# Hand-off of the first three expert blocks to the scatter-add: scaling, send order and the start of the Pool loop

A Trainium2 kernel in raw Bass, reviewed for correctness before it was run.

## The reference

~~~python
import numpy as np
import jax
import jax.numpy as jnp
def _softmax(x, axis=-1):
    return jax.nn.softmax(x, axis=axis)
def _gelu(x):
    return jax.nn.gelu(x, approximate=True)
def _silu(x):
    return jax.nn.silu(x)
def _sigmoid(x):
    return jax.nn.sigmoid(x)
def _layernorm(x, axis=-1, eps=1e-05):
    m = jnp.mean(x, axis=axis, keepdims=True)
    v = jnp.var(x, axis=axis, keepdims=True)
    return (x - m) / jnp.sqrt(v + eps)
def _scatter_add(tgt, idx, src, axis=0):
    return tgt.at[idx].add(src)
def _segment_sum(src, seg, n):
    return jax.ops.segment_sum(src, seg, n)
kernel_name = 'mk_flamingo_gated_d1_seqx_r4_21e41c'
def setup_inputs(seed: int=0):
    np.random.seed(seed)
    _w = jnp.asarray
    def _rec_inputs():
        import jax
        import jax.numpy as jnp
        _rk = jax.random.key(seed)
        x = -0.0005207 + 1.001 * jax.random.normal(jax.random.fold_in(_rk, 1), (8, 256, 512), jnp.float32)
        _lenS = 256 - jax.random.randint(jax.random.fold_in(_rk, 7), (8,), 0, max(1, 256 // 4) + 1, jnp.int32)
        _lenS2 = 256 - jax.random.randint(jax.random.fold_in(_rk, 8), (8,), 0, max(1, 256 // 4) + 1, jnp.int32)
        _ctx_2048P = jax.random.normal(jax.random.fold_in(_rk, 11), (8, 16, 512), jnp.float32)
        _ctx_2048c = jax.random.dirichlet(jax.random.fold_in(_rk, 511), 0.3 * jnp.ones((16,), jnp.float32), (8, 256))
        _ctx_2048t = jnp.einsum('bsk,bkd->bsd', _ctx_2048c, _ctx_2048P)
        _ctx_2048t = _ctx_2048t * jax.lax.rsqrt(jnp.mean(jnp.square(_ctx_2048t)) + 1e-12) * 0.953939
        ctx_2048 = -0.000514642 + 1.00011 * (_ctx_2048t + 0.3 * jax.random.normal(jax.random.fold_in(_rk, 611), (8, 256, 512), jnp.float32))
        _g = jax.random.normal(jax.random.fold_in(_rk, 9001), (2, 1), jnp.float32)
        _g = jnp.sign(_g) * jnp.maximum(jnp.abs(_g), 1.0) + (_g == 0) * 1.0
        g_xattn = _g[0]
        g_ffn = _g[1]
        return (x, ctx_2048, g_xattn, g_ffn)
    x, ctx_2048, g_xattn, g_ffn = _rec_inputs()
    def _L0_xattn_setup():
        import jax, jax.numpy as jnp
        import numpy as np
        from math import sqrt
        key = jax.random.key(seed)
        kq, kk, kv = jax.random.split(key, 3)
        B, D, N = (8, 128, 512)
        Q = jax.random.normal(kq, (B, D, N), dtype=jnp.float32)
        K = jax.random.normal(kk, (B, D, N), dtype=jnp.float32)
        V = jax.random.normal(kv, (B, D, N), dtype=jnp.float32)
        return {'Q': Q, 'K': K, 'V': V}
    _L0_xattn_all = _L0_xattn_setup()
    _L0_xattn_in = {k: v for k, v in _L0_xattn_all.items() if k in ()}
    del _L0_xattn_all
    def _L0_ffn_setup():
        import jax, jax.numpy as jnp
        import numpy as np
        ALPHA = 1.702
        LIMIT = 7.0
        EPS = 1e-05
        TOP_K = 4
        key = jax.random.key(seed)
        ks = jax.random.split(key, 8)
        B, S, H, I, E = (2, 128, 512, 512, 16)
        return {'x': jax.random.normal(ks[0], (B, S, H), jnp.float32), 'norm_w': jnp.ones((H,), jnp.float32), 'gate_w': jax.random.normal(ks[1], (E, H), jnp.float32) * 0.02, 'gate_b': jax.random.normal(ks[2], (E,), jnp.float32) * 0.02, 'w1': jax.random.normal(ks[3], (E, 2 * I, H), jnp.float32) * 0.02, 'b1': jax.random.normal(ks[4], (E, 2 * I), jnp.float32) * 0.02, 'w2': jax.random.normal(ks[5], (E, H, I), jnp.float32) * 0.02, 'b2': jax.random.normal(ks[6], (E, H), jnp.float32) * 0.02}
    _L0_ffn_all = _L0_ffn_setup()
    _L0_ffn_in = {k: v for k, v in _L0_ffn_all.items() if k in ('norm_w', 'gate_w', 'gate_b', 'w1', 'b1', 'w2', 'b2')}
    del _L0_ffn_all
    return {'x': x, 'ctx_2048': ctx_2048, 'g_xattn': g_xattn, 'g_ffn': g_ffn, 'L0_ffn_norm_w': _L0_ffn_in['norm_w'], 'L0_ffn_gate_w': _L0_ffn_in['gate_w'], 'L0_ffn_gate_b': _L0_ffn_in['gate_b'], 'L0_ffn_w1': _L0_ffn_in['w1'], 'L0_ffn_b1': _L0_ffn_in['b1'], 'L0_ffn_w2': _L0_ffn_in['w2'], 'L0_ffn_b2': _L0_ffn_in['b2']}
def reference(x, ctx_2048, g_xattn, g_ffn, L0_ffn_norm_w, L0_ffn_gate_w, L0_ffn_gate_b, L0_ffn_w1, L0_ffn_b1, L0_ffn_w2, L0_ffn_b2):
    import jax
    import jax.numpy as jnp
    def _L0_xattn_ref(Q, K, V):
        import jax, jax.numpy as jnp
        import numpy as np
        from math import sqrt
        dk = Q.shape[1]
        x = jnp.einsum('bdn,bdm->bnm', Q, K) / sqrt(dk)
        score = jax.nn.sigmoid(x)
        out = jnp.einsum('bvn,bnm->bvm', V, score)
        return out
    def _L0_ffn_ref(x, norm_w, gate_w, gate_b, w1, b1, w2, b2):
        import jax, jax.numpy as jnp
        import numpy as np
        ALPHA = 1.702
        LIMIT = 7.0
        EPS = 1e-05
        TOP_K = 4
        B, S, H = x.shape
        M = B * S
        E = gate_w.shape[0]
        xf = x.reshape(M, H)
        t = xf * jax.lax.rsqrt(jnp.mean(xf * xf, axis=-1, keepdims=True) + EPS) * norm_w
        logits = t @ gate_w.T + gate_b
        vals, idx = jax.lax.top_k(logits, TOP_K)
        gates_k = jax.nn.softmax(vals, axis=-1)
        G = jnp.zeros((M, E), x.dtype).at[jnp.arange(M)[:, None], idx].set(gates_k)
        h = jnp.einsum('mh,eoh->emo', t, w1) + b1[:, None, :]
        a = jnp.minimum(h[..., ::2], LIMIT)
        b = jnp.clip(h[..., 1::2], -LIMIT, LIMIT)
        act = a * jax.nn.sigmoid(ALPHA * a) * (b + 1.0)
        y = jnp.einsum('emi,edi->emd', act, w2) + b2[:, None, :]
        delta = jnp.einsum('me,emd->md', G, y)
        return x + delta.reshape(B, S, H)
    x = x + jnp.tanh(g_xattn[0]) * _L0_xattn_ref(_layernorm(x, axis=-1), ctx_2048, ctx_2048)
    x = x + jnp.tanh(g_ffn[0]) * _L0_ffn_ref(_layernorm(x, axis=-1), L0_ffn_norm_w, L0_ffn_gate_w, L0_ffn_gate_b, L0_ffn_w1, L0_ffn_b1, L0_ffn_w2, L0_ffn_b2)
    return x
_drawn_inputs = setup_inputs
def setup_inputs(seed=0):
    import zlib
    import numpy as np
    out = dict(_drawn_inputs(seed))
    spreads = {'L0_ffn_norm_w': (1.0, 0.6)}
    factors = {'L0_ffn_gate_w': 8.0,
     'L0_ffn_gate_b': 8.0,
     'L0_ffn_w1': 8.0,
     'L0_ffn_b1': 8.0,
     'L0_ffn_w2': 8.0,
     'L0_ffn_b2': 64.0}
    for name, (base, spread) in spreads.items():
        noise = np.random.default_rng([zlib.crc32(name.encode()), seed]).standard_normal(out[name].shape)
        drawn = base * np.exp(spread * noise) if base else spread * noise
        out[name] = jnp.asarray(drawn.astype(out[name].dtype))
    for name, factor in factors.items():
        out[name] = (out[name] * factor).astype(out[name].dtype)
    return out
~~~

## The kernel before

This version passed the check below.

Parts that the change does not touch are left out, as marked.

~~~python
import math
from contextlib import ExitStack
import concourse.bass as bass
from concourse import mybir
ALU = mybir.AluOpType
ACT = mybir.ActivationFunctionType
AX = mybir.AxisListType
F32 = mybir.dt.float32
F32R = mybir.dt.float32r
I32 = mybir.dt.int32
U32 = mybir.dt.uint32
P = 128
TOPK = 4
EARLY = 3
LIMIT = 7.0
ALPHA = 1.702
SIGMOID_LIMIT = 1.0 / (1.0 + math.exp(-ALPHA * LIMIT))
EPS = 1e-5
DMA = 16
PIECE = 1024
def gated_attention_moe(nc, x, ctx_k, ctx_v, gates_in, norm_w, gate_wt, gate_b, w_cat, b_cat, out):
    T, H = x.shape
    B = ctx_v.shape[0]
    S = T // B
    E = gate_b.shape[0]
    I = H
    J = S // P
    KT = H // P
    WCOLS = w_cat.shape[2]
    W1COLS = KT * 2 * I
    NP1 = W1COLS // PIECE
    NPW = WCOLS // PIECE
    SHARE = NPW // 3
    PER_LOAD = 1
    LOADS = NPW // PER_LOAD
    BPE = T // P
    CAP = E * BPE
    MAXB = T * TOPK // P + E + 6
    MAXG = MAXB + 5
    PAIRS = J * TOPK
    t_rows = nc.dram_tensor("t_rows", [T + 2 * P, H], F32, kind="Internal").ap()
    list_rows = nc.dram_tensor("list_rows", [P * CAP, 2], F32, kind="Internal").ap()
    with ExitStack() as ctx:
        def sb(name, shape, dt=F32, stack=ctx):
            return stack.enter_context(nc.sbuf_tensor(name, shape, dt))
        def sem(name):
            return ctx.enter_context(nc.semaphore(name))
# ... lines 48 to 152 left out
        ps = [ctx.enter_context(nc.psum_tensor(f"bank{i}", [P, 512], F32)) for i in range(8)]
# ... lines 154 to 178 left out
        base_ready, t_ready = sem("base_ready"), sem("t_ready")
        base_out, t_out = sem("base_out"), sem("t_out")
        tt_mm, tt_ready = sem("tt_mm"), sem("tt_ready")
        logit_mm, diff_ready, sig_ready = sem("logit_mm"), sem("diff_ready"), sem("sig_ready")
        logit_read = sem("logit_read")
        chosen_ready, rank_mm, entry_ready = sem("chosen_ready"), sem("rank_mm"), sem("entry_ready")
        carry_ready = sem("carry_ready")
        list_out, list_late, list_in = sem("list_out"), sem("list_late"), sem("list_in")
        first_in, first_more = sem("first_in"), sem("first_more")
        count_mm, col_ready, col_mm, table_ready = sem("count_mm"), sem("col_ready"), sem("col_mm"), sem("table_ready")
        pool_gate = sem("pool_gate")
        raw_in = [sem(f"raw_in{k}") for k in range(LOADS)]
        bias_in = sem("bias_in")
        hi_ready, lo_ready = sem("hi_ready"), sem("lo_ready")
        gathered, second_in, third_in = sem("gathered"), sem("second_in"), sem("third_in")
        xt_mm, xt_hi_ready, xt_ready = sem("xt_mm"), sem("xt_hi_ready"), sem("xt_ready")
        a_mm, b_mm, b_read = sem("a_mm"), sem("b_mm"), sem("b_read")
        a_ready, sg_ready, hid_ready = sem("a_ready"), sem("sg_ready"), sem("hid_ready")
        ht_mm, ht_hi_ready, ht_ready = sem("ht_mm"), sem("ht_hi_ready"), sem("ht_ready")
        y_mm, y_ready, yo_ready = sem("y_mm"), sem("y_ready"), sem("yo_ready")
        gate_set, index_set, added = sem("gate_set"), sem("index_set"), sem("added")
        last_set, yl_ready = sem("last_set"), sem("yl_ready")
        x_v = x.rearrange("(b j p) h -> b p j h", j=J, p=P)
        k_v = ctx_k.rearrange("(b j p) h -> b p j h", j=J, p=P)
        v_v = ctx_v.rearrange("b (n p) s -> b p n s", p=P)
        out_v = out[0:T, :].rearrange("(b j p) h -> b p j h", j=J, p=P)
        t_v = t_rows[0:T, :].rearrange("(b j p) h -> b p j h", j=J, p=P)
        def wait_past(eng, s, value):
            if not isinstance(value, int) or value > 0:
                eng.wait_ge(s, value)
        def entries_of(b):
            own = max(b - (B - 3), 0) if isinstance(b, int) else 0
            return places[own], entries[own]
        def rows_of(g):
            if not isinstance(g, int):
                return xg
            return xg_second if g in (1, 4) else xg_third if g == 2 else xg
        def at(view, b):
            return view[bass.ds(b, 1)].squeeze(0) if not isinstance(b, int) else view[b]
        def last_of(eng, e):
            return eng.snap(eng.value_load(last_block[0:1, e], min_val=0, max_val=MAXB - EARLY) + EARLY)
        def over_experts(eng, block, alone=None):
            def more(e, parity, share, start, end):
                with eng.If(start < end):
                    if alone is None or share == 3:
                        with eng.Fori(start, end) as before:
                            block(e, parity, before + 1, before, False, 3)
                    else:
                        block(e, parity, start + 1, start, False, share)
                        more(e, parity, share + 1, start + 1, end)
                if alone is not None and share < 3:
                    with eng.If(end <= start):
                        for k in range(share, 3):
                            alone(e, parity, k, start)
            def expert(e, parity):
                before = last_of(eng, bass.ds(e - 1, 1))
                end = last_of(eng, bass.ds(e, 1))
                block(e, parity, before + 1, before, True, 0)
                more(e, parity, 1, before + 1, end)
            eng.wait_ge(table_ready, 1)
            more(0, 0, 3, EARLY, last_of(eng, slice(0, 1)))
            with eng.Fori(1, E - 1, 2) as e:
                expert(e, 1)
                expert(e + 1, 0)
            expert(E - 1, (E - 1) % 2)
            return last_of(eng, slice(E - 1, E))
        block_ = ctx.enter_context(nc.Block())
        @block_.sync
        def _(sp):
            def load_raw(e, parts):
                for k in parts:
                    c = slice(k * PER_LOAD * PIECE, (k + 1) * PER_LOAD * PIECE)
                    sp.dma_start(raw[:, c], w_cat[bass.ds(e, 1), :, c].squeeze(0)).then_inc(raw_in[k], DMA)
            def load_bias(e, parity):
                sp.dma_start(bias[:, parity, :], b_cat[bass.ds(e, 1), :].squeeze(0).partition_broadcast(P)
                             ).then_inc(bias_in, DMA)
            for j in range(J):
                sp.dma_start(x_sb[:, 0, j], x_v[0, :, j]).then_inc(x_in if j == J - 1 else x_tile_in, DMA)
            sp.dma_start(k_sb[:], at(k_v, 0)).then_inc(k_in, DMA)
            for dst, src in ((gate_in_sb[:], gates_in.partition_broadcast(P)),
                             (norm_w_bc[:], norm_w.partition_broadcast(P)),
                             (gate_b_bc[:], gate_b.partition_broadcast(P)),
# ... lines 261 to 263 left out
            def load_x(b):
                sp.wait_ge(x_in, DMA * b)
                sp.dma_start(x_sb[:, bass.ds(b % 4, 1)].squeeze(1), at(x_v, b)).then_inc(x_in, DMA)
            def load_k(b):
                sp.wait_ge(s_mm[KT - 1], b)
# ... lines 269 to 272 left out
            def stores(b):
                sp.wait_ge(t_ready, J * (b + 1))
                sp.dma_start(at(t_v, b), t_sb[:]).then_inc(t_out, DMA)
                sp.wait_ge(base_ready, b + 1)
                sp.dma_start(at(out_v, b), base[:]).then_inc(base_out, DMA)
            for i in (1, 2, 3):
                sp.wait_ge(x_in, DMA * i)
# ... lines 280 to 319 left out
            sp.wait_ge(list_late, DMA * PAIRS * 2)
            sp.dma_start(lists[:, 0:CAP, :], list_rows.rearrange("(p c) w -> p c w", p=P)).then_inc(list_in, DMA)
            sp.wait_ge(table_ready, 1)
            def expert_loads(e, parity, last_prev):
                sp.wait_ge(y_ready, last_prev + 1)
                load_bias(e + 1, 1 - parity)
            def raw_loads(e):
                for k in range(LOADS):
                    sp.wait_ge(hi_ready, NPW * (e + 1) + (k + 1) * PER_LOAD)
                    sp.wait_ge(lo_ready, NPW * (e + 1) + (k + 1) * PER_LOAD)
                    load_raw(e + 2, [k])
            raw_loads(0)
# ... lines 332 to 343 left out
        def _(pool):
# ... lines 345 to 354 left out
            def scatter_entries(b, out=list_out):
                pool.wait_ge(entry_ready, b + 1)
                pool.sem_inc(pool_gate, 1)
                place, entry = entries_of(b)
                for j in range(J):
                    for k in range(TOPK):
                        pool.indirect_dma_start(
                            out=list_rows, out_offset=bass.IndirectOffsetOnAxis(
                                ap=place[:, j, k:k + 1].bitcast(U32), axis=0),
                            in_=entry[:, j, k, :], in_offset=None).then_inc(out, DMA)
            pool.wait_ge(pads_out, DMA)
            scatter_entries(0)
            with pool.Fori(1, B - 3) as b:
                scatter_entries(b)
            def column(n):
                return pool.value_load(block_col[0:1, bass.ds(n, 1)], min_val=0, max_val=CAP + 2)
            def gather_early(k, column_of, into, landed):
                pool.tensor_copy(first_idx[:, k:k + 1], column_of).then_inc(pool_own, 1)
                pool.wait_ge(pool_own, k + 1)
                pool.sem_inc(pool_gate, 1)
                pool.indirect_dma_start(
                    out=into[:].bitcast(F32), out_offset=None, in_=t_rows,
                    in_offset=bass.IndirectOffsetOnAxis(ap=first_idx[:, k:k + 1], axis=0)).then_inc(landed, DMA)
            def gather(g):
                c = column(g + 1)
                pool.wait_ge(gathered, DMA * (g - 3))
                pool.sem_inc(pool_gate, 1)
                pool.tensor_copy(gather_idx[:], lists[:, bass.ds(c, 1), 0]).then_inc(pool_own, 1)
                pool.wait_ge(xt_mm, 4 if isinstance(g, int) and g == 5 else g)
                pool.wait_ge(pool_own, g + 1)
                pool.sem_inc(pool_gate, 1)
                pool.indirect_dma_start(
                    out=xg[:].bitcast(F32), out_offset=None, in_=t_rows,
                    in_offset=bass.IndirectOffsetOnAxis(ap=gather_idx[:], axis=0)).then_inc(gathered, DMA)
            def send(n, listed):
                wait_past(pool, added, DMA * (n - 1))
                pool.sem_inc(pool_gate, 1)
                pool.tensor_copy(add_idx[:], listed[:, 0:1]).then_inc(index_set, 1)
                if not isinstance(n, int):
                    pool.wait_ge(gate_set, n)
                    pool.wait_ge(y_ready, n)
                    pool.sem_inc(pool_gate, 1)
                    pool.tensor_scalar(y_out[:], y_sb[:], add_gate[:, 0:1], None, ALU.mult).then_inc(yo_ready, 1)
                pool.wait_ge(index_set, n)
                pool.wait_ge(yo_ready, n)
                pool.sem_inc(pool_gate, 1)
                pool.indirect_dma_start(
                    out=out, out_offset=bass.IndirectOffsetOnAxis(ap=add_idx[:], axis=0),
                    in_=y_out[:], in_offset=None, compute_op=ALU.add).then_inc(added, DMA)
            def add_rows(n):
                listed = lists[:, bass.ds(column(n), 1), :].squeeze(1)
                pool.wait_ge(yo_ready, n - 1)
                pool.sem_inc(pool_gate, 1)
                pool.tensor_copy(add_gate[:], listed[:, 1:2]).then_inc(gate_set, 1)
                send(n, listed)
            pool.wait_ge(first_in, DMA)
            pool.wait_ge(t_out, DMA * (B - 3))
            pool.wait_ge(spare_out, 2 * DMA)
            gather_early(0, first_list[:, 0:1, 0], xg, gathered)
            gather_early(1, first_list[:, 1:2, 0], xg_third, third_in)
            scatter_entries(B - 3)
            pool.wait_ge(first_more, DMA)
            pool.wait_ge(t_out, DMA * (B - 2))
            gather_early(2, first_list[:, 2:3, 0], xg_second, second_in)
            scatter_entries(B - 2, list_late)
            scatter_entries(B - 1, list_late)
            pool.wait_ge(base_out, DMA * B)
            pool.wait_ge(list_in, DMA)
            pool.wait_ge(t_out, DMA * B)
            pool.wait_ge(xt_mm, 2)
            gather_early(3, lists[:, 2:3, 0], xg, gathered)
            send(1, first_list[:, 0, :])
            gather_early(4, lists[:, 3:4, 0], xg_second, second_in)
            pool.wait_ge(table_ready, 1)
            def block(e, parity, g, before, first, share):
                if isinstance(e, int) and e == 0:
                    gather(g + 2)
                    add_rows(before)
                else:
                    add_rows(before)
                    gather(g + 2)
            pool.sem_inc(gate_set, 2)
            gather(5)
            send(2, lists[:, 1, :])
            last = over_experts(pool, block)
            final = lists[:, bass.ds(column(last + 1), 1), :].squeeze(1)
            pool.tensor_copy(last_gate[:], final[:, 1:2]).then_inc(last_set, 1)
            pool.tensor_copy(last_idx[:], final[:, 0:1]).then_inc(last_set, 1)
            add_rows(last)
            pool.wait_ge(last_set, 2)
            pool.wait_ge(yl_ready, 1)
            pool.indirect_dma_start(
                out=out, out_offset=bass.IndirectOffsetOnAxis(ap=last_idx[:], axis=0),
                in_=y_last[:], in_offset=None, compute_op=ALU.add).then_inc(added, DMA)
            pool.wait_ge(added, DMA * (last + 1))
            pool.wait_ge(gathered, DMA * last)
            pool.wait_ge(second_in, 2 * DMA)
            pool.wait_ge(third_in, DMA)
        @block_.scalar
        def _(act):
            def split_hi(e, parity, k):
                c = slice(k * PIECE, (k + 1) * PIECE)
                act.wait_ge(raw_in[k // PER_LOAD], DMA * (e + 1))
                act.activation(w_hi[parity][:, c], raw[:, c], ACT.Copy).then_inc(hi_ready, 1)
            def roots(r):
                act.wait_ge(radicand_ready, r + 1)
                act.activation(root[:], radicand[:], ACT.Sqrt).then_inc(root_ready, 1)
            def x_of(b, j):
                if isinstance(b, int):
                    return x_sb[:, b % 4, j, :]
                return x_sb[:, bass.ds(b % 4, 1), j, :].squeeze(1)
            def q_rows(b):
                act.wait_ge(norm_ready, b + 1)
                wait_past(act, s_mm[KT - 1], b)
                for j in range(J - 1 if isinstance(b, int) and b == 0 else J):
                    ins = act.activation(q[:, j, :], x_of(b, j), ACT.Identity, scale=inverse[:, 0, j:j + 1],
                                         bias=shift[:, 0, j:j + 1])
                ins.then_inc(q_ready, 1)
            def z_rows(b):
                act.wait_ge(norm_ready, b + 3)
                wait_past(act, t_ready, J * b)
                for j in range(J):
                    act.activation(z[:, j, :], x1[:, j, :], ACT.Identity, scale=inverse[:, 1, j:j + 1],
                                   bias=shift[:, 1, j:j + 1]).then_inc(z_ready, 1)
            def base_rows(b):
                wait_past(act, base_out, DMA * b)
                for j in range(J):
                    ins = act.activation(base[:, j, :], x1[:, j, :], ACT.Identity, scale=base_scale[:, j:j + 1],
                                         bias=base_shift[:, j:j + 1])
                ins.then_inc(base_ready, 1)
            def sigmoids(b, ns):
                for n in ns:
                    act.wait_ge(s_mm[n], b + 1)
                    if n == 0:
                        wait_past(act, o_mm[J - 1], b)
                    act.activation(score[:, n, :], ps_s[n % 3][:], ACT.Sigmoid, scale=float(S) ** -0.5
                                   ).then_inc(s_sig[n], 1)
            def turned_out(b):
                wait_past(act, logit_mm, b)
                for j in range(J):
                    act.wait_ge(tt_mm, J * b + j + 1)
                    act.activation(t_t[:, j].rearrange("p k t -> p (k t)"), ps_t[j][:], ACT.Copy
                                   ).then_inc(tt_ready, 1)
            def gate_sigmoid(b):
# ... lines 499 to 507 left out
            act.wait_ge(ident_ready, 1)
            act.activation(ident_r[:], ident[:], ACT.Copy).then_inc(ident_r_ready, 1)
            act.wait_ge(pool_const, 3)
            act.activation(upper_r[:], upper[:], ACT.Copy)
            act.wait_ge(dve_const, 1)
            act.activation(ones_r[:], ones[:], ACT.Copy).then_inc(count_const, 1)
            def round_(b, q_row=True, pieces=()):
                sigmoids(b, [0])
# ... lines 516 to 525 left out
            round_(1)
            with act.Fori(2, B - 3) as b:
                round_(b)
            round_(B - 3, pieces=range(0, 2))
            round_(B - 2, pieces=range(2, 4))
            round_(B - 1, False, pieces=range(4, NPW))
            def rows_turned(g):
                act.wait_ge(xt_mm, g + 1)
                wait_past(act, b_mm, g)
                act.activation(xt_hi[:].rearrange("p k t -> p (k t)"), ps_x[:], ACT.Copy).then_inc(xt_hi_ready, 1)
            act.sem_inc(ht_ready, 1)
            def hidden_turned(g):
                act.wait_ge(ht_mm, g + 1)
                act.activation(ht_hi[:].rearrange("p k t -> p (k t)"), ps_h[:], ACT.Copy).then_inc(ht_hi_ready, 1)
            def split_some(e, parity, share, start, end):
                if share < 3 and not (isinstance(e, int) and e == E - 1):
                    for k in range(share * SHARE + start, share * SHARE + end):
                        split_hi(e + 1, 1 - parity, k)
            def gate_of_rows(g):
                act.wait_ge(a_ready, g + 1)
                act.activation(up_s[:], up_a[:], ACT.Sigmoid, scale=ALPHA).then_inc(sg_ready, 1)
            def scale_rows(n, listed):
                wait_past(act, added, DMA * (n - 1))
                act.wait_ge(y_ready, n)
                act.activation(y_out[:], y_sb[:], ACT.Copy, scale=listed[:, 1:2]).then_inc(yo_ready, 1)
            def block(e, parity, g, before, first, share):
                hidden_turned(before)
                split_some(e, parity, share, 0, SHARE // 2)
                gate_of_rows(g)
                rows_turned(g + 1)
                split_some(e, parity, share, SHARE // 2, SHARE)
            rows_turned(0)
            roots(B + 1)
            z_rows(B - 1)
            turned_out(B - 1)
            gate_of_rows(0)
            rows_turned(1)
            gate_sigmoid(B - 1)
            base_rows(B - 1)
            act.wait_ge(x1_ready, B)
            for k in range(0, NP1):
                split_hi(1, 1, k)
            hidden_turned(0)
            rows_turned(2)
            gate_of_rows(1)
            hidden_turned(1)
            scale_rows(1, first_list[:, 0, :])
            gate_of_rows(2)
            for k in range(NP1, NPW):
                split_hi(1, 1, k)
            hidden_turned(2)
            rows_turned(3)
            gate_of_rows(3)
            act.wait_ge(list_in, DMA)
            scale_rows(2, lists[:, 1, :])
            rows_turned(4)
            def alone(e, parity, share, start):
                if isinstance(e, int) and e == E - 1:
                    return
                act.wait_ge(y_mm, start)
                split_some(e, parity, share, 0, SHARE)
            last = over_experts(act, block, alone)
            hidden_turned(last)
            act.wait_ge(last_set, 1)
            act.wait_ge(y_ready, last + 1)
            act.activation(y_last[:], y_sb[:], ACT.Copy, scale=last_gate[:, 0:1]).then_inc(yl_ready, 1)
        @block_.vector
        def _(dve):
            class Own:
                def __init__(self):
                    self.base, self.k = 0, 0
                def next_round(self, base):
                    self.base, self.k = base, 0
            own = Own()
            def link(ins, gate=False):
                own.k += 1
                ins.then_inc(vec, 1)
                dve.wait_ge(vec, own.base + own.k)
                if gate:
                    dve.sem_inc(dve_gate, 1)
            dve.memset(ones[:], 1.0)
            dve.memset(carry[:].bitcast(F32), 0.0)
            dve.memset(zeros[:], 0.0).then_inc(dve_const, 1)
            def x_of(b, j):
                if isinstance(b, int):
                    return x_sb[:, b % 4, j, :]
                return x_sb[:, bass.ds(b % 4, 1), j, :].squeeze(1)
            def norm_stats(which, src, arrived=None):
                for j in range(J):
                    if arrived:
# ... lines 616 to 621 left out
            def q_stats(b):
                def arrived(j):
                    if isinstance(b, int) and b == 0 and j < J - 1:
                        dve.wait_ge(x_tile_in, DMA * (j + 1))
                    elif j == 0 or (isinstance(b, int) and b == 0):
                        dve.wait_ge(x_in, DMA * (b + 1))
                norm_stats(0, lambda j: x_of(b, j), arrived)
            def radicands():
                dve.tensor_scalar(radicand[:, 0, :], mv[:, 0, :, 1], EPS, None, ALU.add)
                link(dve.tensor_scalar(radicand[:, 1, :], mv[:, 1, :, 1], EPS, None, ALU.add))
                dve.scalar_tensor_tensor(out=radicand[:, 2, :], in0=radicand[:, 1, :], scalar=EPS,
                                         in1=mv[:, 1, :, 1], op0=ALU.mult, op1=ALU.add).then_inc(radicand_ready, 1)
            def inverses(r, only_q=False):
                dve.wait_ge(root_ready, r + 1)
                link(dve.reciprocal(inverse[:], root[:]))
                wait_past(dve, q_ready, min(r, B) if isinstance(r, int) else r)
                dve.scalar_tensor_tensor(out=shift[:], in0=mv[:, :, :, 0], scalar=-1.0, in1=inverse[:, 0:2, :],
                                         op0=ALU.mult, op1=ALU.mult).then_inc(norm_ready, 1)
# ... lines 640 to 660 left out
            def token_rows(b):
                wait_past(dve, t_out, DMA * b)
                wait_past(dve, tt_mm, J * b)
                for j in range(J):
                    dve.wait_ge(z_ready, J * b + j + 1)
                    dve.scalar_tensor_tensor(out=t_sb[:, j, :], in0=z[:, j, :], scalar=rrms[:, j:j + 1],
                                             in1=norm_w_bc[:], op0=ALU.mult, op1=ALU.mult).then_inc(t_ready, 1)
            def choose(b, floor=None, experts=2):
                dve.wait_ge(logit_mm, b + 1)
                if floor is not None:
# ... lines 671 to 705 left out
            def enter(b):
# ... lines 707 to 722 left out
                ins.then_inc(carry_ready, 1)
            def split_lo(e, parity, k):
                c = slice(k * PIECE, (k + 1) * PIECE)
                dve.wait_ge(hi_ready, NPW * e + k + 1)
                dve.tensor_tensor(w_lo[parity][:, c], raw[:, c], w_hi[parity][:, c].bitcast(F32), ALU.subtract
                                  ).then_inc(lo_ready, 1)
# ... lines 729 to 757 left out
            link(dve.tensor_scalar(minus_tanh[:], tanh_g[:], -1.0, None, ALU.mult))
            def round_(b, q_stat=True, enters=True, pieces=(), floor=None):
                attended(b - 1)
                radicands()
# ... lines 762 to 788 left out
            def hidden_lo(g):
                dve.wait_ge(ht_hi_ready, g + 1)
                dve.tensor_tensor(ht_lo[:].rearrange("p k t -> p (k t)"), ps_h[:],
                                  ht_hi[:].rearrange("p k t -> p (k t)").bitcast(F32), ALU.subtract
                                  ).then_inc(ht_ready, 1)
            def out_rows(g, parity):
                dve.wait_ge(y_mm, g + 1)
                wait_past(dve, yo_ready, g)
                dve.tensor_tensor(y_sb[:], ps_y[:], bias[:, parity, 2 * I:], ALU.add).then_inc(y_ready, 1)
            def split_some(e, parity, share, start, end):
                if share < 3 and not (isinstance(e, int) and e == E - 1):
# ... lines 800 to 813 left out
            def mix_rows(g):
# ... lines 815 to 818 left out
                dve.scalar_tensor_tensor(out=hid[:], in0=up_a[:], scalar=LIMIT, in1=up_u[:],
                                         op0=ALU.min, op1=ALU.mult).then_inc(hid_ready, 1)
            def block(e, parity, g, before, first, share):
                own.next_round(dve.snap(g * links_b + (start_b - 4 * links_b)))
                hidden_lo(before)
# ... lines 824 to 829 left out
                mix_rows(g)
                out_rows(before, 1 - parity if first else parity)
                split_some(e, parity, share, 0, SHARE)
            def alone(e, parity, share, start):
                split_some(e, parity, share, 0, SHARE)
            attended(B - 2)
# ... lines 836 to 839 left out
            enter(B - 3)
            for k in range(NP1, NPW):
                split_lo(0, 0, k)
            choose(B - 2, 2 * P, 1)
            attended(B - 1, [0])
# ... lines 845 to 855 left out
            choose(B - 1)
            weigh(B - 1)
            split_lo(1, 1, 0)
            enter(B - 1)
            clip_rows(0)
            mix_rows(0)
            gate_rows(1, 0)
            linear_rows(1, 0)
            hidden_lo(0)
            split_lo(1, 1, 1)
            split_lo(1, 1, 2)
            dve.wait_ge(base_ready, B)
            split_lo(1, 1, 3)
            rows_lo(2)
            clip_rows(1)
            mix_rows(1)
            out_rows(0, 0)
            dve.wait_ge(bias_in, 2 * DMA)
            gate_rows(2, 1)
            hidden_lo(1)
            linear_rows(2, 1)
            split_lo(1, 1, NPW - 2)
            dve.wait_ge(base_out, DMA * B)
            split_lo(1, 1, NPW - 1)
            clip_rows(2)
            mix_rows(2)
            out_rows(1, 0)
            hidden_lo(2)
            rows_lo(3)
            dve.wait_ge(count_mm, 1)
            link(dve.tensor_scalar(n_f[:], ps_r[:, 0:E], float(P - 1), None, ALU.add))
            link(dve.tensor_copy(n_i[:], n_f[:]))
            link(dve.tensor_scalar(n_i[:], n_i[:], P.bit_length() - 1, None, ALU.logical_shift_right))
            link(dve.tensor_copy(n_f[:], n_i[:]))
            link(dve.tensor_tensor(n_f[:], n_f[:], least[:], ALU.max))
            link(dve.tensor_tensor_scan(n_end[:], ones[:, 0:E], n_f[:], 0.0, ALU.mult, ALU.add))
            link(dve.tensor_scalar(n_end[:, 0:1], n_end[:, 0:1], 1.0, None, ALU.add))
            link(dve.tensor_scalar(skip[:], n_end[:], -1.0 - EARLY, None, ALU.add))
            dve.tensor_copy(last_block[:], skip[:])
            link(dve.tensor_scalar(n_f[:], n_f[:], -1.0, float(BPE), ALU.mult, ALU.add))
            link(dve.tensor_scalar(n_f[:, 0:1], n_f[:, 0:1], 1.0, None, ALU.add))
            link(dve.scalar_tensor_tensor(out=passed[:], in0=n_end[:], scalar=iota_p[:, 0:1], in1=n_f[:],
                                          op0=ALU.is_le, op1=ALU.mult))
            link(dve.tensor_reduce(col_p[:], passed[:, 0:E - 1], AX.X, ALU.add))
            dve.scalar_tensor_tensor(out=col_p[:], in0=col_p[:], scalar=-1.0, in1=iota_p[:],
                                     op0=ALU.add, op1=ALU.add).then_inc(col_ready, 1)
            gate_rows(3, 0)
            dve.wait_ge(col_mm, 1)
            dve.tensor_copy(block_col[0:1, 4:], ps_g[0:1, 3:MAXG]).then_inc(table_ready, 1)
            linear_rows(3, 0)
            rows_lo(4)
            clip_rows(3)
            mix_rows(3)
            out_rows(2, 1)
            start_b = own.base + own.k
            links_b = 2
            last = over_experts(dve, block, alone)
            hidden_lo(last)
            out_rows(last, (E - 1) % 2)
        @block_.tensor
        def _(pe):
            def scores(b, ns):
                for n in ns:
                    if n == 0:
                        pe.wait_ge(q_ready, b + 1)
                        if isinstance(b, int) and b == 0:
                            pe.wait_ge(q_tile_ready, 1)
                        pe.wait_ge(k_in, DMA * (b + 1))
                    if n == 0:
                        wait_past(pe, s_sig[KT - 1], b)
                    elif n == 3:
                        pe.wait_ge(s_sig[0], b + 1)
                    for j in range(J):
                        ins = pe.matmul(ps_s[n % 3][:], q[:, j, n * P:(n + 1) * P], k_sb[:, j, :],
                                        start=j == 0, stop=j == J - 1)
# ... lines 931 to 974 left out
            pe.wait_ge(count_const, 1)
            def round_(b, before=True):
                scores(b, [0])
                if before:
# ... lines 979 to 992 left out
            def turn_rows(g):
                if isinstance(g, int) and g in (1, 4):
                    pe.wait_ge(second_in, DMA * (1 if g == 1 else 2))
                elif isinstance(g, int) and g == 2:
                    pe.wait_ge(third_in, DMA)
                else:
                    pe.wait_ge(gathered, DMA * ({0: 1, 3: 2}.get(g, g - 2) if isinstance(g, int) else g - 2))
                wait_past(pe, xt_ready, g)
                turn(ps_x[:].bitcast(F32R), rows_of(g)).then_inc(xt_mm, 1)
# ... lines 1002 to 1021 left out
            def linear_product(g, parity):
                wait_past(pe, b_read, g)
                product(ps_b, xt_hi, xt_lo, w_hi[parity], w_lo[parity], I, 2 * I).then_inc(b_mm, 1)
            def block(e, parity, g, before, first, share):
                if first:
                    pe.wait_ge(hi_ready, NPW * e + NP1)
                    pe.wait_ge(lo_ready, NPW * e + NP1)
                gate_product(g, parity)
                turn_hidden(before)
                linear_product(g, parity)
                turn_rows(g + 1)
                down(before, 1 - parity if first else parity)
                if first:
                    pe.wait_ge(hi_ready, NPW * (e + 1))
                    pe.wait_ge(lo_ready, NPW * (e + 1))
            def keep_clock_up(count):
                for _ in range(count):
                    pe.matmul(ps_g[:], ident_r[:], w_hi[0][:, 0:512], start=True, stop=True)
# ... lines 1040 to 1058 left out
            linear_product(0, 0)
            keep_clock_up(9)
            turn_t(B - 1)
            router(B - 1)
            turn_rows(1)
            keep_clock_up(6)
            gate_product(1, 0)
            ranks(B - 1)
            linear_product(1, 0)
            turn_hidden(0)
            turn_rows(2)
            pe.wait_ge(carry_ready, B + 1)
            pe.matmul(ps_r[:, 0:E], ones_r[:], carry[:], start=True, stop=True).then_inc(count_mm, 1)
            keep_clock_up(4)
            pe.wait_ge(hi_ready, NPW)
            pe.wait_ge(lo_ready, NPW)
            down(0, 0)
            pe.wait_ge(hi_ready, NPW + NP1)
            pe.wait_ge(lo_ready, NPW + NP1)
            gate_product(2, 1)
            turn_hidden(1)
            linear_product(2, 1)
            down(1, 0)
            keep_clock_up(4)
            turn_hidden(2)
            turn_rows(3)
            keep_clock_up(4)
            pe.wait_ge(hi_ready, 2 * NPW)
            pe.wait_ge(lo_ready, 2 * NPW)
            down(2, 1)
            gate_product(3, 0)
            pe.wait_ge(col_ready, 1)
            pe.matmul(ps_g[0:1, 0:P], col_p[:], ident[:], start=True, stop=True).then_inc(col_mm, 1)
            linear_product(3, 0)
            turn_rows(4)
            last = over_experts(pe, block)
            keep_clock_up(2)
            turn_hidden(last)
            keep_clock_up(6)
            down(last, (E - 1) % 2)
def kernel(**inputs):
    import numpy as np
    import concourse.bacc as bacc
    from concourse.bass_utils import run_bass_kernel_spmd
    x = np.asarray(inputs["x"])
    c = np.asarray(inputs["ctx_2048"])
    w1 = np.asarray(inputs["L0_ffn_w1"])
    b1 = np.asarray(inputs["L0_ffn_b1"])
    w2 = np.asarray(inputs["L0_ffn_w2"])
    B, S, H = x.shape
# ... lines 1109 to 1112 left out
    arrays = {
# ... lines 1114 to 1119 left out
        "in_gate_b": np.asarray(inputs["L0_ffn_gate_b"]),
        "in_w": np.concatenate([w1, w2], axis=2),
        "in_b": np.concatenate([b1, np.asarray(inputs["L0_ffn_b2"])], axis=1),
    }
    arrays = {k: np.ascontiguousarray(v) for k, v in arrays.items()}
    nc = bacc.Bacc("TRN2", target_bir_lowering=False, num_devices=1)
    args = [nc.dram_tensor(k, v.shape, mybir.dt.from_np(v.dtype), kind="ExternalInput").ap()
            for k, v in arrays.items()]
    out = nc.dram_tensor("out_rows", [B * S + 256, H], F32, kind="ExternalOutput").ap()
    gated_attention_moe(nc, *args, out)
    r = run_bass_kernel_spmd(nc, [arrays], core_ids=[0])
    return r.results[0]["out_rows"][:B * S].reshape(B, S, H)
~~~

## The change

With the change the scatter-adds of blocks 0, 1 and 2 are all outside the steady loop, so that their results leave sooner and the loop starts with less work pending. ScalarE scales all three from the early lists in `first_list`, and block 1 uses the otherwise idle `y_last` and `last_idx`, so its send need not wait for block 0's buffers to be free. Pool gathers blocks 5 and 6 ahead and enters `over_experts` one trip later through a new `start` argument. VectorE and TensorE work is reordered so that `out_rows(1, 0)` and `out_rows(2, 1)` come earlier.

~~~diff
--- before.py
+++ after.py
@@ -216,9 +216,9 @@
         def at(view, b):
             return view[bass.ds(b, 1)].squeeze(0) if not isinstance(b, int) else view[b]
         def last_of(eng, e):
             return eng.snap(eng.value_load(last_block[0:1, e], min_val=0, max_val=MAXB - EARLY) + EARLY)
-        def over_experts(eng, block, alone=None):
+        def over_experts(eng, block, alone=None, start=EARLY):
             def more(e, parity, share, start, end):
                 with eng.If(start < end):
                     if alone is None or share == 3:
                         with eng.Fori(start, end) as before:
@@ -235,9 +235,9 @@
                 end = last_of(eng, bass.ds(e, 1))
                 block(e, parity, before + 1, before, True, 0)
                 more(e, parity, 1, before + 1, end)
             eng.wait_ge(table_ready, 1)
-            more(0, 0, 3, EARLY, last_of(eng, slice(0, 1)))
+            more(0, 0, 3, start, last_of(eng, slice(0, 1)))
             with eng.Fori(1, E - 1, 2) as e:
                 expert(e, 1)
                 expert(e + 1, 0)
             expert(E - 1, (E - 1) % 2)
@@ -400,8 +400,16 @@
                 pool.sem_inc(pool_gate, 1)
                 pool.indirect_dma_start(
                     out=out, out_offset=bass.IndirectOffsetOnAxis(ap=add_idx[:], axis=0),
                     in_=y_out[:], in_offset=None, compute_op=ALU.add).then_inc(added, DMA)
+            def send_second(listed):
+                pool.tensor_copy(last_idx[:], listed[:, 0:1]).then_inc(index_set, 1)
+                pool.wait_ge(index_set, 2)
+                pool.wait_ge(yo_ready, 2)
+                pool.sem_inc(pool_gate, 1)
+                pool.indirect_dma_start(
+                    out=out, out_offset=bass.IndirectOffsetOnAxis(ap=last_idx[:], axis=0),
+                    in_=y_last[:], in_offset=None, compute_op=ALU.add).then_inc(added, DMA)
             def add_rows(n):
                 listed = lists[:, bass.ds(column(n), 1), :].squeeze(1)
                 pool.wait_ge(yo_ready, n - 1)
                 pool.sem_inc(pool_gate, 1)
@@ -422,22 +430,20 @@
             pool.wait_ge(list_in, DMA)
             pool.wait_ge(t_out, DMA * B)
             pool.wait_ge(xt_mm, 2)
             gather_early(3, lists[:, 2:3, 0], xg, gathered)
+            gather_early(4, lists[:, 3:4, 0], xg_second, second_in)
             send(1, first_list[:, 0, :])
-            gather_early(4, lists[:, 3:4, 0], xg_second, second_in)
+            send_second(first_list[:, 2, :])
+            send(3, first_list[:, 1, :])
             pool.wait_ge(table_ready, 1)
+            pool.sem_inc(gate_set, 3)
+            gather(5)
+            gather(6)
             def block(e, parity, g, before, first, share):
-                if isinstance(e, int) and e == 0:
-                    gather(g + 2)
-                    add_rows(before)
-                else:
-                    add_rows(before)
-                    gather(g + 2)
-            pool.sem_inc(gate_set, 2)
-            gather(5)
-            send(2, lists[:, 1, :])
-            last = over_experts(pool, block)
+                add_rows(before)
+                gather(g + 2)
+            last = over_experts(pool, block, start=EARLY + 1)
             final = lists[:, bass.ds(column(last + 1), 1), :].squeeze(1)
             pool.tensor_copy(last_gate[:], final[:, 1:2]).then_inc(last_set, 1)
             pool.tensor_copy(last_idx[:], final[:, 0:1]).then_inc(last_set, 1)
             add_rows(last)
@@ -543,12 +549,12 @@
                         split_hi(e + 1, 1 - parity, k)
             def gate_of_rows(g):
                 act.wait_ge(a_ready, g + 1)
                 act.activation(up_s[:], up_a[:], ACT.Sigmoid, scale=ALPHA).then_inc(sg_ready, 1)
-            def scale_rows(n, listed):
-                wait_past(act, added, DMA * (n - 1))
+            def scale_rows(n, listed, into, sent):
+                wait_past(act, added, DMA * sent)
                 act.wait_ge(y_ready, n)
-                act.activation(y_out[:], y_sb[:], ACT.Copy, scale=listed[:, 1:2]).then_inc(yo_ready, 1)
+                act.activation(into[:], y_sb[:], ACT.Copy, scale=listed[:, 1:2]).then_inc(yo_ready, 1)
             def block(e, parity, g, before, first, share):
                 hidden_turned(before)
                 split_some(e, parity, share, 0, SHARE // 2)
                 gate_of_rows(g)
@@ -568,17 +574,17 @@
             hidden_turned(0)
             rows_turned(2)
             gate_of_rows(1)
             hidden_turned(1)
-            scale_rows(1, first_list[:, 0, :])
+            scale_rows(1, first_list[:, 0, :], y_out, 0)
             gate_of_rows(2)
             for k in range(NP1, NPW):
                 split_hi(1, 1, k)
             hidden_turned(2)
+            scale_rows(2, first_list[:, 2, :], y_last, 0)
             rows_turned(3)
+            scale_rows(3, first_list[:, 1, :], y_out, 1)
             gate_of_rows(3)
-            act.wait_ge(list_in, DMA)
-            scale_rows(2, lists[:, 1, :])
             rows_turned(4)
             def alone(e, parity, share, start):
                 if isinstance(e, int) and e == E - 1:
                     return
@@ -873,15 +879,15 @@
             dve.wait_ge(bias_in, 2 * DMA)
             gate_rows(2, 1)
             hidden_lo(1)
             linear_rows(2, 1)
-            split_lo(1, 1, NPW - 2)
-            dve.wait_ge(base_out, DMA * B)
-            split_lo(1, 1, NPW - 1)
             clip_rows(2)
             mix_rows(2)
             out_rows(1, 0)
+            split_lo(1, 1, NPW - 2)
             hidden_lo(2)
+            dve.wait_ge(base_out, DMA * B)
+            split_lo(1, 1, NPW - 1)
             rows_lo(3)
             dve.wait_ge(count_mm, 1)
             link(dve.tensor_scalar(n_f[:], ps_r[:, 0:E], float(P - 1), None, ALU.add))
             link(dve.tensor_copy(n_i[:], n_f[:]))
@@ -898,16 +904,16 @@
                                           op0=ALU.is_le, op1=ALU.mult))
             link(dve.tensor_reduce(col_p[:], passed[:, 0:E - 1], AX.X, ALU.add))
             dve.scalar_tensor_tensor(out=col_p[:], in0=col_p[:], scalar=-1.0, in1=iota_p[:],
                                      op0=ALU.add, op1=ALU.add).then_inc(col_ready, 1)
+            out_rows(2, 1)
             gate_rows(3, 0)
             dve.wait_ge(col_mm, 1)
             dve.tensor_copy(block_col[0:1, 4:], ps_g[0:1, 3:MAXG]).then_inc(table_ready, 1)
             linear_rows(3, 0)
             rows_lo(4)
             clip_rows(3)
             mix_rows(3)
-            out_rows(2, 1)
             start_b = own.base + own.k
             links_b = 2
             last = over_experts(dve, block, alone)
             hidden_lo(last)
@@ -1078,12 +1084,11 @@
             gate_product(2, 1)
             turn_hidden(1)
             linear_product(2, 1)
             down(1, 0)
-            keep_clock_up(4)
             turn_hidden(2)
+            keep_clock_up(12)
             turn_rows(3)
-            keep_clock_up(4)
             pe.wait_ge(hi_ready, 2 * NPW)
             pe.wait_ge(lo_ready, 2 * NPW)
             down(2, 1)
             gate_product(3, 0)
~~~

## The check

The check is the build for the chip, then a run in the instruction-level simulator with its race detector on. The run must end, and the outputs must be finite and agree with the reference within bounds. The ways it can end:

A. it passes
B. a data race: two accesses to the same memory (SBUF, PSUM or DRAM) that nothing orders, a PSUM bank conflict among them
C. a semaphore race: a wait that different increments can meet, or an increment or clear that is not ordered with a wait and can change what the wait sees
D. deadlock or hang: instructions wait on each other for ever, whether the build finds the cycle, the simulator stops, or the run times out
E. NaN or inf turns up in an output or on the way
F. wrong values: finite, but they differ from the reference by more than the check allows
G. a read of memory that was never written or still holds another tile's data, or an access out of bounds
H. the build refuses the kernel: no space, an operand or instruction that the hardware rules do not allow, or a check of the builder such as low-precision accumulation
I. the chip stops the program with an error

## The review, before the run

**Least trusted: `added` around `send_second`.** In the old code each early send waited for the one before. `send(n)` opens with `wait_past(pool, added, DMA * (n - 1))`. `send(2)` also needed `yo_ready` 2, which ScalarE gave only after its own wait on `added` 16. At that wait only `send(1)` could have raised the semaphore.

The new `send_second` has no wait on `added`. It waits for `index_set` 2 and `yo_ready` 2. `yo_ready` 2 comes from `scale_rows(2, first_list[:, 2, :], y_last, 0)`, where `sent` is 0, so that path does not wait on `added` either. `send_second` can therefore be issued while the DMA of `send(1)` is still in flight, and both do `.then_inc(added, DMA)`.

ScalarE then runs `scale_rows(3, first_list[:, 1, :], y_out, 1)`, which waits for `added` ≥ 16 and overwrites `y_out`, the source of `send(1)`. Sixteen can be the 16 of `send(1)`, the 16 of `send_second`, or a mixture such as 10 + 6. The Trainium skill, page "DMA: Bandwidth & Descriptors", says that a wait on one semaphore shared by two DMAs in flight can pass before the first has landed, and that one queue does not order their completion.

Nothing else closes the gap:
- Between the two scalings ScalarE does only `rows_turned(3)`, which depends on `xt_mm` and `b_mm`.
- `y_ready` 3 comes from `out_rows(2, 1)`, which needs `y_mm` 3 and `yo_ready` 2.
- Pool's own wait for 32 in `send(3)` is sound because it is the full total, but it does not order ScalarE's wait.

Other parts of the kernel avoid this pattern. `load_x` waits `x_in` ≥ `DMA * b` before issuing the next load, early gathers in flight together use `gathered`, `third_in` and `second_in`, and `raw_in` is one semaphore per load. The last two sends do overlap on `added`, but the only wait after them is for the full `DMA * (last + 1)`.

**Checked and found safe**
- `index_set`: 1, 2, 3 from the early sends, then n in the loop. `gate_set` is preset to 3, and `add_rows(4)` brings it to 4.
- `pool_own`: five early gathers, then `gather(5)` waits 6 and `gather(6)` waits 7.
- `gathered`: 2 before `gather(5)`, 3 before `gather(6)`. `xg` is guarded by `xt_mm` 4 and 6. TensorE's first trip gives `xt_mm` 6 and needs only `gather(5)`.
- Loop start 4: the unconditional gather of `lists[:, 3:4, 0]` as block 4 implies that expert 0 ends at block 4 or later. The skipped trip's `add_rows(3)` and `gather(6)` are done by hand, so sends still total `last + 1`.
- `first_list` columns match the gathers: `xg_second` (block 1) came from column 2, `xg_third` (block 2) from column 1. Their loads reach ScalarE through Pool, the gather, TensorE and `y_ready`.
- `y_sb`: `out_rows(2, 1)` waits `yo_ready` 2, and the loop's `out_rows(3)` waits 3.
- `y_last` and `last_idx` at the end: Pool has passed `added` 32 before it raises `last_set`.
- No cycle: `send(3)` needs `scale_rows(3)`, which needs `out_rows(2, 1)` and `down(2, 1)`. None of these needs `gather(5)`.
- `split_lo` keeps its piece order, and the `base_out` wait still precedes piece `NPW - 1`. The moved clock matmuls write `ps_g` before its next real use.
- `send(1)` and `send_second` add rows of one expert, so their tokens are distinct.
- Numerics are unchanged: same products, same gates.

The allocation of `y_last` is not shown, so an alias with an earlier-phase buffer remains a small risk.

Chances: A 14%, B 10%, C 68%, D 3%, E 0.5%, F 2%, G 1.5%, H 0.5%, I 0.5%.

Forecast: C

## The result

The version failed with a semaphore race.

~~~text
SemaphoreRace: Activation (I-1761) waits for semaphore $188 added >= 16, which can be met by Pool (I-621) (incremented it to 16) and also by Pool (I-628) (incremented it to 32): on hardware the wait may pass after either.
~~~

## The repair

A later version passed the same check. Against the failing version:

~~~diff
--- before.py
+++ after.py
@@ -576,19 +576,19 @@
             gate_of_rows(1)
             hidden_turned(1)
             scale_rows(1, first_list[:, 0, :], y_out, 0)
             gate_of_rows(2)
             for k in range(NP1, NPW):
                 split_hi(1, 1, k)
             hidden_turned(2)
             scale_rows(2, first_list[:, 2, :], y_last, 0)
             rows_turned(3)
-            scale_rows(3, first_list[:, 1, :], y_out, 1)
+            scale_rows(3, first_list[:, 1, :], y_out, 2)
             gate_of_rows(3)
             rows_turned(4)
             def alone(e, parity, share, start):
                 if isinstance(e, int) and e == E - 1:
                     return
                 act.wait_ge(y_mm, start)
                 split_some(e, parity, share, 0, SHARE)
             last = over_experts(act, block, alone)
             hidden_turned(last)
~~~

## Why

**The fault.** ScalarE fills `y_out` twice in the early part: for block 0 with `scale_rows(1, first_list[:, 0, :], y_out, 0)`, and for block 2 with `scale_rows(3, first_list[:, 1, :], y_out, 1)`. Before the second fill, the DMA of `send(1)` must have finished reading `y_out`. The only guard for that is `wait_past(act, added, DMA * sent)` with `sent` 1, a wait for `added` ≥ 16.

That number is sound only if no other DMA can raise `added` before `send(1)` has completed. In the old version this held. `send(2)` began with `wait_past(pool, added, DMA * (n - 1))`, and it also needed `yo_ready` 2, which ScalarE gave only after its own wait for 16.

The change removes both barriers. `send_second` waits for `index_set` 2 and `yo_ready` 2 and for nothing on `added`. `yo_ready` 2 comes from `scale_rows(2, first_list[:, 2, :], y_last, 0)`. With `sent` 0, `wait_past` emits no wait at all, since it skips an integer that is not above zero.

One possible order of events:
1. ScalarE scales block 0, and Pool issues `send(1)` from `y_out`.
2. ScalarE scales block 1 into `y_last` with no wait on `added`.
3. Pool issues `send_second`, which also ends in `.then_inc(added, DMA)`, while `send(1)` may still be in flight.
4. ScalarE reaches its wait for 16. The increments of either DMA, or some of each, can meet it.

The message states this: Activation's wait for `added` >= 16 "can be met by Pool (I-621) (incremented it to 16) and also by Pool (I-628) (incremented it to 32)". The log does not print which source lines the two numbers belong to. By count they are the first and second DMA to raise `added`, which Pool's code order makes `send(1)` and `send_second`. The third, `send(3)`, cannot have been issued yet, because it needs `yo_ready` 3, which ScalarE raises after this wait.

**The repair.** Its single changed line passes 2 in place of 1, so ScalarE waits for `added` ≥ 32. That is the full total of the two DMAs that can be outstanding, so it is met only when both have finished. `y_out` is then free.

This cures the fault and does more than quiet the check: the count now implies that `send(1)` is complete. It adds no cycle, because `send_second` needs nothing from ScalarE later than `yo_ready` 2, which ScalarE raises earlier in its own program, and the repaired version ran to its end. The price is that block 2's scaling also waits for block 1's scatter, which does not use `y_out`.

Everything else in the change stayed as it was in the version that passed. The `start` argument, the early `gather(6)`, the preset of `gate_set` to 3 and the moved `out_rows`, `split_lo` and `keep_clock_up` calls are therefore not faults that the check reports. Nor is the overlap of the two sends itself the fault, since the passing version keeps it.

A separate semaphore for `send_second` would let ScalarE wait for `send(1)` alone. It would also require changing the later totals on `added`, and a wait on the new semaphore before `send(3)`, whose block belongs to another expert and may name the same rows of `out` as block 1 (not run).

**What is not settled.** The run shows that the wait is ambiguous. It does not show `y_out` being overwritten too early, nor any wrong value.

## On a chip

It could do harm: if some DMA engines finish both scatters before another has finished `send(1)`, the count can reach 16 early, and ScalarE can then overwrite `y_out` while rows of block 0 are still being read from it, so wrong rows could be added into `out`. This rests on the code and on the Trainium skill's page "DMA: Bandwidth & Descriptors", which reports stale data on trn2 when two DMAs in flight share one semaphore; how often it would happen here was not run.

## The review in hindsight

The review named the cause and the letter. The deciding step was to ask, for the changed wait, which DMAs could already have raised the semaphore: "The new `send_second` has no wait on `added`", followed by the check that `yo_ready` 2 does not pass through a wait on `added` either, because `sent` is 0 there. It also worked out why the old code was safe, which showed exactly what the change had removed.

It separated the sound waits on the same semaphore from the unsound one: Pool's wait for 32 before `send(3)` is a full total, and so is the last wait for `DMA * (last + 1)`. The repair follows the same reasoning by raising ScalarE's wait to the full total. The items it listed as safe agree with the repaired version, which passed with those lines unchanged.

## What to carry to other kernels

When a change lets a second DMA start before the first has finished, look up every wait on the semaphore they share, on all engines, and not only on the engine that issues them. Where nothing holds the second DMA back until the first has completed, a wait for less than the full total of the increments that can have been issued by then may be met by a mixture of both, and does not show that the first has finished. Giving the second DMA its own source buffer and index tile does not make such a wait sound while the completion count is still shared. Where the two DMAs are to stay in flight together, remedies to consider are a wait for the full total, or a semaphore of its own for each DMA in flight, with every later wait and count checked again.
